# A change to a kernel

A Trainium2 kernel in raw Bass. Each change is traced through the code before it is run; then its result is given, and at the end why.

## The inputs

From the reference program:

~~~python
kernel_name = 'mk_adaln_attn_ffn_d1_seqx_r8_3b5f33'
~~~

The reference program's inputs, by name, type and shape:

~~~text
x: float32 [32, 128, 128]
cond_512: float32 [32, 64]
L0_cond_weight: float32 [128, 128]
L0_cond_bias: float32 [128]
L0_cond_affine_w: float32 [128, 64]
L0_cond_affine_b: float32 [128]
L0_attn_Wq: float32 [128, 1024]
L0_attn_Wk: float32 [128, 256]
L0_attn_Wv: float32 [128, 256]
L0_attn_Wpost: float32 [1024, 128]
L0_cond2_k_aff_w: float32 [128, 64]
L0_cond2_k_aff_b: float32 [128]
L0_cond2_k_w: float32 [128, 128]
L0_cond2_k_b: float32 [128]
L0_cond2_o_aff_w: float32 [128, 64]
L0_cond2_o_aff_b: float32 [128]
L0_cond2_o_w: float32 [128, 128]
L0_cond2_o_b: float32 [128]
L0_ffn_gate_w: float32 [8, 128]
L0_ffn_W1: float32 [8, 128, 128]
L0_ffn_b1: float32 [8, 128]
L0_ffn_W2: float32 [8, 128, 128]
L0_ffn_b2: float32 [8, 128]
~~~

## The kernel

This version passes the check below. Parts that the changes do not touch are left out, as marked.

~~~python
from contextlib import ExitStack
import numpy as np
import concourse.bass as bass
from concourse import mybir
F32 = mybir.dt.float32
BF16 = mybir.dt.bfloat16
I32 = mybir.dt.int32
ALU = mybir.AluOpType
ACT = mybir.ActivationFunctionType
AX = mybir.AxisListType
P = 128
BATCH = 32
TOKENS = BATCH * P
COND = 64
GROUPS, HPG, KEY = 4, 4, 64
HEADS = GROUPS * HPG
PAIRS = GROUPS // 2
# ... lines 18 to 20 left out
EXPERTS = 8
CAP = int(1.25 * TOKENS / EXPERTS)
QUAD = 4
# ... lines 24 to 28 left out
EARLY, RECENT = range(BATCH - QUAD), range(BATCH - QUAD, BATCH)
LOOP_FROM, LOOP_TO = 4, BATCH - 2
def build(nc, xT, condT, aff_wT, aff_b, mod_wT, mod_b, wq, wk, wv, wpost, gate_wT,
          w1, b1T, w2, b2, out):
    ctx = ExitStack()
    with ctx:
        def sb(name, shape, dt=F32):
            return ctx.enter_context(nc.sbuf_tensor(name, shape, dt))
        def pb(name, shape, dt=F32):
            return ctx.enter_context(nc.psum_tensor(name, shape, dt))
        def sem(name):
            return ctx.enter_context(nc.semaphore(name))
        x_all = sb("x_all", [P, TOKENS])
        tok_all = sb("tok_all", [P, TOKENS])
        acc_all = sb("acc_all", [P, BATCH, P])
# ... lines 44 to 51 stand in the diff
        cond_sb = sb("cond_sb", [COND, BATCH])
        affw_sb = sb("affw_sb", [COND, 3, P])
        affb_sb = sb("affb_sb", [P, 3])
        modw_sb = sb("modw_sb", [P, 3, P])
        modb_sb = sb("modb_sb", [P, 3])
        wq_sb = sb("wq_sb", [P, HEADS * KEY])
        wk_sb = sb("wk_sb", [P, GROUPS * KEY])
        wv_sb = sb("wv_sb", [P, GROUPS * KEY])
# ... lines 60 to 65 left out
        style = sb("style", [P, 3, BATCH])
        demod = sb("demod", [P, 3, BATCH])
# ... lines 68 to 72 left out
        newton = sb("newton", [P, 3, BATCH])
        xs = sb("xs", [P, 2, P])
        y_raw = sb("y_raw", [P, P])
        yT = sb("yT", [P, P])
        qT = sb("qT", [P, 2, PAIRS, HPG, P])
        q16 = sb("q16", [P, 2, PAIRS, HPG, P], BF16)
# ... lines 79 to 86 stand in the diff
        attT = sb("attT", [P, CHUNKS, P])
        x1s = sb("x1s", [P, P])
        kxT = sb("kxT", [P, P])
        kx2 = sb("kx2", [P, 2, 2 * P])
        pair = sb("pair", [P, SHIFTS, P])
        score = sb("score", [P, MH, 2 * MH])
# ... lines 93 to 100 left out
        mix = sb("mix", [P, P])
        mixT = sb("mixT", [P, P])
# ... lines 103 to 126 left out
        bank_s = pb("bank_s", [P, HPG, P])
        bank_t = [pb(f"bank_t{i}", [P, HPG, P]) for i in range(2)]
        bank_a = [pb(f"bank_a{i}", [P, 512]) for i in range(2)]
        misc = [pb(f"misc{i}", [P, QUAD, P]) for i in range(3)]
# ... lines 131 to 135 left out
        s_ld_mod, s_ld_modw, s_ld_x0, s_ld_x, s_ld_qkv = (sem("ld_mod"), sem("ld_modw"), sem("ld_x0"),
                                                         sem("ld_x"), sem("ld_qkv"))
        s_ld_post, s_ld_ffn = sem("ld_post"), sem("ld_ffn")
        s_out = sem("out_written")
        s_const, s_blank, s_zero, s_warm = sem("const"), sem("blank"), sem("zero"), sem("warm")
        s_style_mm, s_style, s_sq, s_power_mm = sem("style_mm"), sem("style"), sem("sq"), sem("power_mm")
        s_power, s_root, s_demod = sem("power"), sem("root"), sem("demod")
        s_xs, s_y_mm, s_y_raw, s_yT, s_xy = sem("xs"), sem("y_mm"), sem("y_raw"), sem("yT"), sem("xy")
        s_q_mm, s_q, s_kv_mm, s_k, s_v = sem("q_mm"), sem("q"), sem("kv_mm"), sem("k"), sem("v")
        s_q16, s_k16 = sem("q16"), sem("k16")
# ... lines 146 to 152 stand in the diff
        s_pair, s_score, s_twice, s_mirror = sem("pair"), sem("score"), sem("twice"), sem("mirror")
        s_hmax, s_shifted, s_weight = sem("hmax"), sem("shifted"), sem("weight")
        s_hden, s_hrden, s_lo, s_hi = sem("hden"), sem("hrden"), sem("lo"), sem("hi")
        s_msum, s_mix, s_mixT_mm, s_mixT = sem("msum"), sem("mix"), sem("mixT_mm"), sem("mixT")
        s_o_mm, s_tok, s_log_mm, s_log = sem("o_mm"), sem("tok"), sem("log_mm"), sem("log")
        s_rt, s_rt_exp, s_cnt_mm, s_gT_mm, s_gT = sem("rt"), sem("rt_exp"), sem("cnt_mm"), sem("gT_mm"), sem("gT")
        s_b2_mm, s_b2 = sem("b2_mm"), sem("b2")
        s_gate_now, s_w2_now, s_b1 = sem("gate_now"), sem("w2_now"), sem("b1")
        s_w1, s_h_mm, s_h, s_e_mm = sem("w1"), sem("h_mm"), sem("h"), sem("e_mm")
        s_e = sem("e")
        ROUTE_STEPS = {}
        def n(b):
            return b + 1
        def need(eng, s, v):
            if not (isinstance(v, int) and v <= 0):
# ... lines 168 to 188 stand in the diff
            with eng.Fori(LOOP_FROM // 2, LOOP_TO // 2) as two:
                slot(two * 2, 0)
                slot(two * 2 + 1, 1)
            for s in range(LOOP_TO, BATCH + 3):
                slot(s, s % 2)
        def s_is(s, number):
            return isinstance(s, int) and s == number
        def late(s):
# ... lines 197 to 204 stand in the diff
            V = nc.vector
# ... lines 206 to 216 stand in the diff
            dve.wait_ge(s_ld_modw, 16)
            V.tensor_tensor(modw_sq[:, :, :], modw_sb[:, :, :], modw_sb[:, :, :], ALU.mult).then_inc(s_sq, 1)
            dve.wait_ge(s_style, 3)
            V.tensor_tensor(style_sq[:, :, :], style[:, :, :], style[:, :, :], ALU.mult).then_inc(s_sq, 1)
            dve.wait_ge(s_power_mm, 1)
            V.tensor_scalar(power[:, :, :], misc[1][:, 0, 0:3 * BATCH].rearrange("p (m b) -> p m b", m=3),
                            EPS, None, ALU.add).then_inc(s_power, 1)
            dve.wait_ge(s_root, 1)
            V.reciprocal(inv_root[:, :, :], root[:, :, :]).then_inc(s_demod, 1)
            dve.wait_ge(s_demod, 1)
            V.tensor_tensor(newton[:, :, :], inv_root[:, :, :], inv_root[:, :, :], ALU.mult).then_inc(s_demod, 1)
            dve.wait_ge(s_demod, 2)
            V.tensor_tensor(newton[:, :, :], newton[:, :, :], power[:, :, :], ALU.mult).then_inc(s_demod, 1)
            dve.wait_ge(s_demod, 3)
            V.tensor_scalar(newton[:, :, :], newton[:, :, :], -0.5, 1.5, ALU.mult, ALU.add).then_inc(s_demod, 1)
            dve.wait_ge(s_demod, 4)
            V.tensor_tensor(demod[:, :, :], newton[:, :, :], inv_root[:, :, :], ALU.mult).then_inc(s_demod, 1)
            dve.wait_ge(s_zero, 4)
            dve.wait_ge(s_owned, 3)
# ... lines 236 to 243 stand in the diff
                V.reciprocal(recip_den[:, g % 2, :].unsqueeze(2), att_bank(g)[:, :, KEY:KEY + 1]).then_inc(s_rden, 1)
            def normalise(s, g):
                need(dve, s_attT_mm, 2 * n(s - 1))
                dve.wait_ge(s_rden, 4 * s + g + 1)
                V.tensor_tensor(att[:, HPG * g:HPG * (g + 1), :], att_bank(g)[:, :, 0:KEY],
                                recip_den[:, g % 2, :].unsqueeze(2).to_broadcast([P, HPG, KEY]),
                                ALU.mult).then_inc(s_att, 1)
# ... lines 251 to 271 left out
            def second_choice(tiles, exps):
# ... lines 273 to 275 left out
                step(V.scalar_tensor_tensor(out=rs, in0=fi, scalar=-2.0, in1=gt, op0=ALU.mult, op1=ALU.add))
                step(V.tensor_reduce(top, rs, AX.X, ALU.max))
                step(V.tensor_tensor(cd, rs, over_e(top), ALU.is_equal))
                step(V.tensor_tensor(cd, cd, over_t(rank8, tiles), ALU.mult))
                step(V.tensor_reduce(key_, cd, AX.X, ALU.max))
                step(V.tensor_tensor(ch, over_t(rank8, tiles), over_e(key_), ALU.is_equal))
                step(V.tensor_tensor(ch, ch, fi, ALU.add))
            def slot(s, j):
# ... lines 284 to 294 stand in the diff
                    V.tensor_tensor(mix_lo[:, :, :].rearrange("p r (h e) -> p r h e", e=MD),
                                    weight[:, jd, 0:MH // 2, :].unsqueeze(3).to_broadcast([P, MH // 2, MH, MD]),
                                    bass.AP(kx2, jd * 2 * P, [[4 * P, P], [MD, MH // 2], [MD, MH], [1, MD]]),
                                    ALU.mult).then_inc(s_lo, 1)
                if D:
                    V.tensor_reduce(h_den[:, :], weight[:, jd, :, :].rearrange("p r h -> p h r"), AX.X,
                                    ALU.add).then_inc(s_hden, 1)
                    dve.wait_ge(s_lo, 4 * d + 1)
                    V.tensor_tensor(mix_lo[:, 0:4, :], mix_lo[:, 0:4, :], mix_lo[:, 4:8, :], ALU.add).then_inc(s_lo, 1)
                if C:
                    dve.wait_ge(s_post_mm, n(c))
                    dve.wait_ge(s_xy, n(c))
                    V.tensor_tensor(x_all[:, col(c)], misc[2][:, 0, :], x_all[:, col(c)], ALU.add).then_inc(s_x1T, 1)
                if D:
# ... lines 309 to 311 left out
                    V.tensor_tensor(mix_lo[:, 0:2, :], mix_lo[:, 0:2, :], mix_lo[:, 2:4, :], ALU.add).then_inc(s_lo, 1)
                    dve.wait_ge(s_lo, 4 * d + 3)
                    V.tensor_tensor(mix_lo[:, 0, :], mix_lo[:, 0, :], mix_lo[:, 1, :], ALU.add).then_inc(s_lo, 1)
                def mixed():
                    if D:
                        dve.wait_ge(s_lo, 4 * d + 4)
                        dve.wait_ge(s_hi, 4 * d + 4)
                        V.tensor_tensor(mix_sum[:, :], mix_lo[:, 0, :], mix_hi[:, 0, :], ALU.add).then_inc(s_msum, 1)
# ... lines 320 to 322 left out
                        V.tensor_tensor(mix[:, :].rearrange("p (h e) -> p h e", e=MD),
                                        mix_sum[:, :].rearrange("p (h e) -> p h e", e=MD),
                                        h_rden[:, :].unsqueeze(2).to_broadcast([P, MH, MD]), ALU.mult).then_inc(s_mix, 1)
                def head_scores():
                    if H:
                        dve.wait_ge(s_pair, n(h))
                        need(dve, s_shifted, n(h - 1))
                        V.tensor_reduce(score[:, 0:SHIFTS, 0:MH], pair[:, :, :].rearrange("p r (h e) -> p r h e", e=MD),
                                        AX.X, ALU.add).then_inc(s_score, 1)
# ... lines 332 to 335 left out
                    if H:
                        dve.wait_ge(s_twice, n(h))
                        top = MH // 2 - 1
                        V.tensor_reduce(score[:, SHIFTS:MH, 0:MH],
                                        bass.AP(score, top * (2 * MH - 1) + MH,
                                                [[2 * MH * MH, P], [-(2 * MH - 1), top], [1, MH], [1, 1]]),
                                        AX.X, ALU.max).then_inc(s_mirror, 1)
# ... lines 343 to 352 left out
                if late(s):
                    head_scores()
                    mixed()
                    if s == BATCH + 2:
                        second_choice(EARLY, 1)
                else:
                    mixed()
                    head_scores()
                if s_is(s, BATCH + 1):
# ... lines 362 to 398 stand in the diff
            second_choice(RECENT, 2)
            ROUTE_STEPS["count"] = step(V.tensor_reduce(count[:, :], chosen[:, :, :].rearrange("p t e -> p e t"),
                                                        AX.X, ALU.add))
            step(V.tensor_reduce(r_key[:, :], gates[:, :, :], AX.X, ALU.add))
            step(V.reciprocal(r_max[:, :], r_key[:, :]))
            step(V.tensor_tensor(gates[:, :, :], gates[:, :, :], over_e(r_max[:, :]), ALU.mult))
            step(V.tensor_tensor(gates[:, :, :], gates[:, :, :], chosen[:, :, :], ALU.mult))
            dve.wait_ge(s_cnt_mm, 1)
            step(V.tensor_scalar(keep[:, :], misc[0][:, 0, 0:EXPERTS], float(CAP), None, ALU.is_le))
# ... lines 408 to 425 left out
            for q in range(QUADS):
                dve.wait_ge(s_b2_mm, q + 1)
                t = acc_all[:, q * QUAD:(q + 1) * QUAD, :]
                V.tensor_tensor(t, t, bank_b[q % len(bank_b)], ALU.add).then_inc(s_b2, 1)
            dve.wait_ge(s_b2, QUADS)
            with dve.Fori(0, runs) as k:
                with dve.Fori(0, QUADS // 2) as two:
                    q = two * 2
                    for i in range(2):
                        dve.wait_ge(s_gate_now, k + 1)
                        dve.wait_ge(s_e_mm, k * QUADS + q + i + 1)
                        for t in range(QUAD):
# ... lines 438 to 440 left out
                            V.scalar_tensor_tensor(out=row, in0=bank_e[i][:, t, :], scalar=gate, in1=row,
                                                   op0=ALU.mult, op1=ALU.add).then_inc(s_e, 1)
        @block.sync
        def _(sp):
# ... lines 445 to 447 left out
            sp.dma_start(modw_sb[:, :, :], mod_wT).then_inc(s_ld_modw, 16)
            half = TOKENS // 2
# ... lines 450 to 453 left out
            sp.dma_start(x_all[:, QUAD * P:half], xT[:, QUAD * P:half]).then_inc(s_ld_x, 16)
            sp.dma_start(x_all[:, half:TOKENS], xT[:, half:TOKENS]).then_inc(s_ld_x, 16)
# ... lines 456 to 460 left out
            sp.wait_ge(s_zero, 2)
# ... lines 462 to 471 left out
        def _(pe):
            mm = nc.tensor.matmul
            pe.wait_ge(s_ld_mod, 64)
            for m in range(3):
                last = mm(misc[0][:, 0, m * BATCH:(m + 1) * BATCH], affw_sb[:, m, :], cond_sb[:, :],
                          start=(m == 0), stop=True, skip_group_check=True)
            last.then_inc(s_style_mm, 1)
            pe.wait_ge(s_sq, 2)
            for m in range(3):
                last = mm(misc[1][:, 0, m * BATCH:(m + 1) * BATCH], modw_sq[:, m, :], style_sq[:, m, :],
                          start=(m == 0), stop=True, skip_group_check=True)
            last.then_inc(s_power_mm, 1)
# ... lines 484 to 493 stand in the diff
                    last = mm(bank_s[:, w, :], q16[rows, j, g // 2, w, :], k16[rows, j, g // 2, :],
                              start=(w == 0), stop=True, skip_group_check=True)
# ... lines 496 to 504 stand in the diff
                        rows = slice(KEY * half, KEY * (half + 1))
                        last = mm(bank_t[half][:, w:w + 2, :], kT[rows, j, p, :], qT[rows, j, p, w:w + 2, :],
                                  start=False, stop=True, skip_group_check=True)
                        if w == HPG - 2:
                            last.then_inc(s_t_mm, 1)
            def attend(s, j, g):
                pe.wait_ge(s_prob, 4 * s + g + 1)
                need(pe, s_att, 4 * s + g - 1)
                for w in range(HPG):
                    last = mm(att_bank(g)[:, w, :], prob[:, g % 2, w, :], v1[:, j, g, :],
# ... lines 515 to 521 stand in the diff
                last.then_inc(s_q_mm, 1)
            def att_transpose(b, half):
                pe.wait_ge(s_att, 4 * b + 2 * half + 2)
                for c in range(4 * half, 4 * half + 4):
                    last = nc.tensor.transpose(misc[1 + half][:, c % 4, :],
                                               att[:, 2 * c:2 * c + 2, :].rearrange("p h e -> p (h e)"),
                                               ident[:, :])
                last.then_inc(s_attT_mm, 1)
            early_ends = (0, 6, 10, 15, 20, 24, len(EARLY))
            parts_early = [EARLY[a:b] for a, b in zip(early_ends, early_ends[1:])]
# ... lines 532 to 537 stand in the diff
                              skip_group_check=True)
                last.then_inc(s_log_mm, 1)
            def x1_transpose(quads):
                pe.wait_ge(s_x1T, BATCH)
                for q in quads:
                    need(pe, s_x1n, q - 3)
                    for t in range(QUAD):
                        last = nc.tensor.transpose(bank_x[q % 4][:, t, :], x_all[:, col(q * QUAD + t)], ident[:, :])
                    last.then_inc(s_x1n_mm, 1)
            def slot(s, j):
                a, c, h, d = s + 1, s - 1, s - 2, s - 3
                A, B, C, H, D = has(a), has(s), has(c), has(h), has(d)
                ja = 1 - j
# ... lines 551 to 574 stand in the diff
                    pe.wait_ge(s_attT, 2 * n(c))
                    for k in range(CHUNKS):
# ... lines 577 to 641 stand in the diff
            slots(pe, slot)
            pe.wait_ge(s_log, 2)
            pe.wait_ge(s_rt, ROUTE_STEPS["count"])
            mm(misc[0][:, 0, 0:EXPERTS], ones[:, :], count[:, :], start=True, stop=True).then_inc(s_cnt_mm, 1)
            x1_transpose(range(QUADS // 2, QUADS))
            pe.wait_ge(s_rt, ROUTE_STEPS["gates"])
            for i in range(2):
                src = gates[:, i * 16:(i + 1) * 16, :].rearrange("p t e -> p (t e)")
                last = nc.tensor.transpose(misc[1][:, i, :], src, ident[:, :])
            last.then_inc(s_gT_mm, 1)
# ... lines 652 to 663 left out
            def output(k, q, i):
# ... lines 665 to 667 left out
                for t in range(QUAD):
                    last = mm(bank_e[i][:, t, :], hT[:, i, t * P:(t + 1) * P],
                              w2_run[:, bass.ds(k, 1), :].rearrange("p a f -> p (a f)"),
                              start=(t == 0), stop=True, skip_group_check=True)
                last.then_inc(s_e_mm, 1)
            pe.wait_ge(s_tok, BATCH)
# ... lines 674 to 689 left out
        def _(act):
            def f(out_, in_, func=ACT.Copy, **kw):
                return nc.scalar.activation(out_, in_, func, **kw)
            act.wait_ge(s_zero, 1)
# ... lines 694 to 697 left out
            gains = (1.0 / COND ** 0.5, 1.0, 1.0)
            for m in range(3):
                f(style[:, m, :], misc[0][:, 0, m * BATCH:(m + 1) * BATCH], ACT.Identity,
                  bias=affb_sb[:, m:m + 1], scale=gains[m]).then_inc(s_style, 1)
            act.wait_ge(s_power, 1)
# ... lines 703 to 709 stand in the diff
                f(prob[:, g % 2, :, :], bank_t[g % 2][:, :, :], ACT.Exp, scale=KEY_SCALE).then_inc(s_prob, 1)
            def copy_q(b, j, half):
# ... lines 712 to 718 stand in the diff
                f(attT[:, 4 * half:4 * half + 4, :], misc[1 + half][:, :, :]).then_inc(s_attT, 1)
            def route_exp(tiles):
                act.wait_ge(s_rt, ROUTE_STEPS["exp", tiles[0]])
                f(gates[:, tiles[0]:tiles[-1] + 1, :], rest[:, tiles[0]:tiles[-1] + 1, :], ACT.Exp).then_inc(s_rt_exp, 1)
            def copy_logits(tiles, products):
                act.wait_ge(s_log_mm, products)
                bank = bank_s if tiles[0] in EARLY else misc[0]
                cols = slice(tiles[0] * EXPERTS, (tiles[-1] + 1) * EXPERTS)
                f(logits[:, tiles[0]:tiles[-1] + 1, :].rearrange("p t e -> p (t e)"),
                  bank[:, :, :].rearrange("p w f -> p (w f)")[:, cols]).then_inc(s_log, 1)
# ... lines 729 to 732 left out
            def narrow_q(b, j, half):
                act.wait_ge(s_q, 2 * b + half + 1)
                need(act, s_s_mm, 4 * n(b - 2))
                f(q16[:, j, half, :, :], qT[:, j, half, :, :]).then_inc(s_q16, 1)
            def slot(s, j):
                a, c, h, d = s + 1, s - 1, s - 2, s - 3
                A, B, C, H, D = has(a), has(s), has(c), has(h), has(d)
                ja, jc, jh, jd = 1 - j, 1 - j, j, 1 - j
                def head_weights():
                    if H:
                        act.wait_ge(s_shifted, n(h))
                        need(act, s_mix, n(h - 2))
                        need(act, s_hi, 4 * n(h - 2))
                        f(weight[:, jh, :, :], shifted[:, :, :], ACT.Exp, scale=MIX_SCALE).then_inc(s_weight, 1)
                if late(s):
                    head_weights()
                if s_is(s, BATCH + 1):
# ... lines 750 to 763 stand in the diff
                    act.wait_ge(s_demod, 5)
# ... lines 765 to 821 stand in the diff
            route_exp(RECENT)
            copy_x1(range(QUADS))
            act.wait_ge(s_gT_mm, 1)
            f(gatesT[:, :, :], misc[1][:, 0:2, :]).then_inc(s_gT, 1)
            def set_expert(k, e):
                f(gate_run[:, bass.ds(k, 1), :].rearrange("p a t -> p (a t)"),
                  gates[:, :, bass.ds(e, 1)].rearrange("p t a -> p (t a)")).then_inc(s_gate_now, 1)
                f(w2_run[:, bass.ds(k, 1), :], w2_sb[:, bass.ds(e, 1), :]).then_inc(s_w2_now, 1)
            def set_hidden(e):
                f(b1_now[:, :], b1_sb[:, bass.ds(e, 1)]).then_inc(s_b1, 1)
                f(w1_now[:, :], w1_sb[:, bass.ds(e, 1), :].rearrange("p a f -> p (a f)")).then_inc(s_w1, 1)
            def relu(count, i):
                act.wait_ge(s_h_mm, count)
                f(hT[:, i, :], bank_t[i][:, :, :].rearrange("p t f -> p (t f)"), ACT.Relu,
                  bias=b1_now[:, :]).then_inc(s_h, 1)
# ... lines 837 to 845 left out
            with act.Fori(0, runs) as k:
# ... lines 847 to 852 left out
                act.wait_ge(s_demod, 5)
                set_hidden(e)
                act.wait_ge(s_b1, k + 2)
                for i in range(2):
                    relu(k * QUADS + (QUADS + 1 + i), i)
        @block.gpsimd
# ... lines 859 to 874 stand in the diff
                A, B, C, H, D = has(a), has(s), has(c), has(h), has(d)
                ja, jc, jh, jd = 1 - j, 1 - j, j, 1 - j
                def xs_of(b, jb):
                    need(pool, s_y_mm, n(b - 2))
                    pool.wait_ge(s_style, 3)
                    G.tensor_tensor(xs[:, jb, :], x_all[:, col(b)],
                                    style[:, 0, bass.ds(b, 1)].to_broadcast([P, P]), ALU.mult).then_inc(s_xs, 1)
                if D:
                    pool.wait_ge(s_weight, n(d))
                    need(pool, s_msum, n(d - 1))
                    G.tensor_tensor(mix_hi[:, :, :].rearrange("p r (h e) -> p r h e", e=MD),
                                    weight[:, jd, MH // 2:MH, :].unsqueeze(3).to_broadcast([P, MH // 2, MH, MD]),
                                    bass.AP(kx2, jd * 2 * P + MD * MH // 2,
                                            [[4 * P, P], [MD, MH // 2], [MD, MH], [1, MD]]),
                                    ALU.mult).then_inc(s_hi, 1)
                    for i, r in enumerate((4, 2, 1)):
# ... lines 891 to 910 stand in the diff
                    G.tensor_tensor(pair[:, :, :],
                                    bass.AP(kx2, jc * 2 * P, [[4 * P, P], [0, SHIFTS], [1, P]]),
                                    bass.AP(kx2, jc * 2 * P, [[4 * P, P], [MD, SHIFTS], [1, P]]),
                                    ALU.mult).then_inc(s_pair, 1)
                if isinstance(s, int) and s == -2:
                    pool.wait_ge(s_ld_x0, 16)
                if isinstance(s, int) and s + 2 == QUAD:
# ... lines 918 to 920 left out
                if isinstance(s, int) and s == 0:
                    for e in range(EXPERTS):
                        G.memset(index8[:, e:e + 1], float(e))
                        last = G.memset(rank8[:, e:e + 1], float(EXPERTS - e))
                    last.then_inc(s_const, 1)
                    pool.wait_ge(s_const, 3)
# ... lines 927 to 955 left out
~~~

## The check

Each version is built for the chip and then run in the instruction-level simulator with its race detector on. The run must end, and the outputs must be finite and agree with the reference within bounds. A version can fail by a data race, a semaphore race, a deadlock, NaN or inf, wrong values, a read of memory that it has not written, or a refusal by the build. The simulator fills memory that was never written with NaN and refuses most reads of bytes that still belong to an earlier tile. The race detector takes semaphore waits and drains, with what follows from them, as order. Queue order serves between TensorE's matmuls and transposes, except in the row-tile case below; on another engine it does not order a compute instruction's write after an earlier compute instruction's read, whatever the distance. It also counts as data races, when nothing orders them, two engines on one PSUM bank and 32-partition quadrant, reads included; two matmuls from different row tiles of one tiling mode into one bank and quadrant; and two Pool instructions in which different Q7 cores both read or both write the same 16 partitions, the cores being counted from each operand's start partition. A wait on an engine's compute instruction covers its earlier compute instructions. Most reads of SBUF or PSUM bytes last written under another tensor's name are refused, padding included.

## Change 1, to the kernel above

~~~diff
--- before.py
+++ after.py
@@ -44,8 +44,8 @@
         logits = sb("logits", [P, BATCH, EXPERTS])
         ident = sb("ident", [P, P])
         ones = sb("ones", [P, P])
-        own_head = sb("own_head", [P, HEADS])
-        own_w = sb("own_w", [P, HPG])
+        ident16 = sb("ident16", [P, P], BF16)
+        own_head = sb("own_head", [P, PAIRS, 2, HPG])
         own_g = sb("own_g", [P, GROUPS])
         g_rows = sb("g_rows", [P, GROUPS, P], BF16)
         neg_diag = sb("neg_diag", [P, 2, HPG, P], BF16)
@@ -79,8 +79,7 @@
         kT = sb("kT", [P, 2, PAIRS, P])
         k16 = sb("k16", [P, 2, PAIRS, P], BF16)
         v1 = sb("v1", [P, 2, GROUPS, KEY + 1])
-        row_max = sb("row_max", [P, P])
-        neg_max = sb("neg_max", [P, P])
+        row_max = sb("row_max", [P, HPG, P], BF16)
         prob = sb("prob", [P, 2, HPG, P])
         recip_den = sb("recip_den", [P, 2, HPG])
         att = sb("att", [P, HEADS, KEY])
@@ -146,7 +145,7 @@
         s_s_mm, s_max, s_t_mm, s_prob = sem("s_mm"), sem("max"), sem("t_mm"), sem("prob")
         s_av_mm, s_rden, s_att = sem("av_mm"), sem("rden"), sem("att")
         s_neg_mm, s_neg = sem("neg_mm"), sem("neg")
-        s_own, s_owned = sem("own"), sem("owned")
+        s_owned = sem("owned")
         s_attT_mm, s_attT = sem("attT_mm"), sem("attT")
         s_post_mm, s_x1T, s_x1s, s_kx_mm, s_kxT = sem("post_mm"), sem("x1T"), sem("x1s"), sem("kx_mm"), sem("kxT")
         s_kxn_mm, s_kx2, s_x1n_mm, s_x1n = sem("kxn_mm"), sem("kx2"), sem("x1n_mm"), sem("x1n")
@@ -168,21 +167,6 @@
                 eng.wait_ge(s, v)
         def has(b):
             return not isinstance(b, int) or 0 <= b < BATCH
-        def bank_users(bank, s):
-            a, c, h, d = s + 1, s - 1, s - 2, s - 3
-            return ((("q0", a, [(s_q, 2 * a + 1)]), ("q1", a, [(s_q, 2 * a + 2)]),
-                     ("kv", a, [(s_v, n(a)), (s_k, n(a))]), ("y", a + 1, [(s_y_raw, n(a + 1))])),
-                    (("att0", c, [(s_attT, 2 * c + 1)]), ("neg", s, [(s_neg, n(s))]), ("kx", c, [(s_kxT, n(c))]),
-                     ("kxn", c, [(s_kx2, n(c))]), ("o", d, [(s_tok, n(d))])),
-                    (("att1", c, [(s_attT, 2 * c + 2)]), ("post", c, [(s_x1T, n(c))]), ("mix", d, [(s_mixT, n(d))])))[bank]
-        def bank_free(eng, bank, s, use):
-            now = bank_users(bank, s)
-            at = [u[0] for u in now].index(use)
-            for _, b, readers in (*reversed(now[:at]), *reversed(bank_users(bank, s - 1))):
-                if has(b):
-                    for sm, v in readers:
-                        eng.wait_ge(sm, v)
-                    return
         def slots(eng, slot):
             for s in range(-2, LOOP_FROM):
                 slot(s, s % 2)
@@ -197,8 +181,8 @@
             return isinstance(s, int) and s > BATCH
         def col(b):
             return bass.ds(b * P, P)
-        def qkv_bank(b, use):
-            return misc[("q0", "q1", "kv").index(use)] if s_is(b, 0) else misc[0]
+        def max_row(g):
+            return KEY * (g % 2) + HPG * (g // 2)
         block = ctx.enter_context(nc.Block())
         @block.vector
         def _(dve):
@@ -206,11 +190,10 @@
             V.memset(ones[:, :], 1.0).then_inc(s_zero, 1)
             V.memset(b2_rows[:, :, :], 0.0).then_inc(s_zero, 1)
             V.memset(v1[:, :, :, :], 1.0).then_inc(s_zero, 1)
-            V.memset(row_max[:, :], 0.0).then_inc(s_zero, 1)
+            V.memset(row_max[:, :, :], 0.0).then_inc(s_zero, 1)
             dve.wait_ge(s_const, 2)
-            V.tensor_reduce(own_w[:, :], own_head[:, :].rearrange("p (g w) -> p w g", w=HPG), AX.X,
-                            ALU.add).then_inc(s_owned, 1)
-            V.tensor_reduce(own_g[:, :], own_head[:, :].rearrange("p (g w) -> p g w", w=HPG), AX.X,
+            V.tensor_copy(ident16[:, :], ident[:, :]).then_inc(s_owned, 1)
+            V.tensor_reduce(own_g[:, :], own_head[:, :, :, :].rearrange("p i h w -> p (i h) w"), AX.X,
                             ALU.add).then_inc(s_owned, 1)
             dve.wait_ge(s_owned, 2)
             V.tensor_copy(g_rows[:, :, :], own_g[:, :].unsqueeze(2).to_broadcast([P, GROUPS, P])).then_inc(s_owned, 1)
@@ -236,8 +219,8 @@
             def group_max(s, g):
                 dve.wait_ge(s_s_mm, 4 * s + g + 1)
                 need(dve, s_neg_mm, n(s - 1))
-                V.tensor_reduce(row_max[:, KEY + HPG * g:KEY + HPG * (g + 1)], bank_s[:, :, :], AX.X,
-                                ALU.max).then_inc(s_max, 1)
+                V.tensor_reduce(bass.AP(row_max, max_row(g), [[HPG * P, P], [P + 1, HPG]]).unsqueeze(2),
+                                bank_s[:, :, :], AX.X, ALU.max).then_inc(s_max, 1)
             def invert(s, g):
                 dve.wait_ge(s_av_mm, 4 * s + g + 1)
                 need(dve, s_att, 4 * s + g - 1)
@@ -284,11 +267,11 @@
                 a, c, h, d = s + 1, s - 1, s - 2, s - 3
                 A, B, C, H, D = has(a), has(s), has(c), has(h), has(d)
                 ja, jc, jh, jd = 1 - j, 1 - j, j, 1 - j
-                if B:
-                    group_max(s, 3)
                 if A:
                     dve.wait_ge(s_yT, n(a))
                     V.tensor_tensor(x_all[:, col(a)], x_all[:, col(a)], yT[:, :], ALU.add).then_inc(s_xy, 1)
+                if B:
+                    group_max(s, 3)
                 if D:
                     dve.wait_ge(s_weight, n(d))
                     need(dve, s_mix, n(d - 1))
@@ -362,37 +345,28 @@
                     dve.wait_ge(s_log, 1)
                     dve.wait_ge(s_const, 3)
                     first_choice(EARLY)
-                if A:
-                    dve.wait_ge(s_k, n(a))
-                    need(dve, s_s_mm, 4 * n(a - 2))
-                    V.tensor_copy(k16[:, ja, :, :], kT[:, ja, :, :]).then_inc(s_k16, 1)
                 if B:
                     invert(s, 0)
-                if B:
                     normalise(s, 0)
-                if B:
                     invert(s, 1)
-                if A:
-                    group_max(a, 0)
-                if B:
                     normalise(s, 1)
-                if A:
-                    group_max(a, 1)
-                if B:
-                    invert(s, 2)
-                if B:
-                    normalise(s, 2)
-                if A:
-                    group_max(a, 2)
-                if B:
-                    invert(s, 3)
-                if B:
-                    normalise(s, 3)
                 if has(a + 1):
                     dve.wait_ge(s_y_raw, n(a + 1))
                     need(dve, s_kv_mm, n(a))
                     need(dve, s_xy, n(a))
                     V.tensor_scalar(yT[:, :], y_raw[:, :], CLAMP, -CLAMP, ALU.min, ALU.max).then_inc(s_yT, 1)
+                if A:
+                    group_max(a, 0)
+                if B:
+                    invert(s, 2)
+                    normalise(s, 2)
+                if A:
+                    group_max(a, 1)
+                if B:
+                    invert(s, 3)
+                    normalise(s, 3)
+                if A:
+                    group_max(a, 2)
             slots(dve, slot)
             dve.wait_ge(s_log, 2)
             first_choice(RECENT)
@@ -484,10 +458,12 @@
             pe.wait_ge(s_power, 1)
             pe.wait_ge(s_const, 1)
             pe.wait_ge(s_owned, 3)
-            pe.wait_ge(s_blank, 3)
+            pe.wait_ge(s_zero, 4)
             pe.wait_ge(s_ld_qkv, 48)
             def scores(s, j, g):
                 need(pe, s_max, 4 * s + g)
+                if g == 0:
+                    need(pe, s_neg, s)
                 pe.wait_ge(s_q16, 2 * s + g // 2 + 1)
                 rows = slice(KEY * (g % 2), KEY * (g % 2 + 1))
                 for w in range(HPG):
@@ -496,9 +472,10 @@
                 last.then_inc(s_s_mm, 1)
             def scores_t(s, j, p):
                 need(pe, s_prob, 4 * s + 2 * p)
-                pe.wait_ge(s_own, n(s))
+                pe.wait_ge(s_neg, n(s))
                 for half in range(2):
-                    mm(bank_t[half][:, :, :], g_rows[:, 2 * p + half, :], neg_diag[:, j, :, :],
+                    rows = slice(KEY * half, KEY * (half + 1))
+                    mm(bank_t[half][:, :, :], g_rows[rows, 2 * p + half, :], neg_diag[rows, j, :, :],
                        start=True, stop=True, skip_group_check=True)
                 for w in range(0, HPG, 2):
                     for half in range(2):
@@ -515,7 +492,7 @@
                               start=(w == 0), stop=True, skip_group_check=True)
                 last.then_inc(s_av_mm, 1)
             def queries(b, half):
-                bank = qkv_bank(b, ("q0", "q1")[half])
+                bank = misc[half]
                 for c in range(4 * half, 4 * half + 4):
                     last = mm(bank[:, c % 4, :], wq_sb[:, c * P:(c + 1) * P], yT[:, :],
                               start=(c % 4 == 0), stop=True, skip_group_check=True)
@@ -532,6 +509,8 @@
             def gate_logits(tiles):
                 bank = bank_s if tiles[0] in EARLY else misc[0]
                 pe.wait_ge(s_tok, tiles[-1] + 1)
+                if tiles[0] == EARLY[0]:
+                    pe.wait_ge(s_neg, BATCH)
                 for b in tiles:
                     last = mm(bank[:, :, :].rearrange("p w f -> p (w f)")[:, b * EXPERTS:(b + 1) * EXPERTS],
                               tok_all[:, col(b)], gate_sb[:, :], start=(b in (EARLY[0], RECENT[0])), stop=True,
@@ -551,24 +530,32 @@
                 if s_is(s, BATCH + 2):
                     gate_logits(RECENT[:-1])
                 if C:
-                    bank_free(pe, 1, s, "att0")
+                    need(pe, s_q, 2 * n(c) + 2 if A else 0)
                     att_transpose(c, 0)
+                if A:
+                    pe.wait_ge(s_yT, n(a))
+                    queries(a, 0)
                 if B:
                     scores(s, j, 3)
                 if C:
-                    bank_free(pe, 2, s, "att1")
+                    if isinstance(s, int) and c > 0:
+                        pe.wait_ge(s_x1T, c)
+                        pe.wait_ge(s_kx2, c)
+                    if has(d - 1):
+                        need(pe, s_tok, d)
                     att_transpose(c, 1)
                 if s_is(s, BATCH):
                     gate_logits(parts_early[2])
                 if A:
-                    pe.wait_ge(s_yT, n(a))
-                    queries(a, 0)
-                if B:
-                    bank_free(pe, 1, s, "neg")
+                    if C:
+                        pe.wait_ge(s_attT, 2 * c + 1)
+                    queries(a, 1)
+                if B:
                     pe.wait_ge(s_max, 4 * s + 4)
-                    nc.tensor.transpose(misc[1][:, 0, :], row_max[:, :], ident[:, :]).then_inc(s_neg_mm, 1)
-                if s_is(s, BATCH - 1):
-                    gate_logits(parts_early[0])
+                    for w in range(HPG):
+                        last = mm(bank_s[:, w, :], row_max[:, w, :], ident16[:, :],
+                                  start=(w == 0), stop=True, skip_group_check=True)
+                    last.then_inc(s_neg_mm, 1)
                 if C:
                     if isinstance(s, int) and c == 0:
                         pe.wait_ge(s_ld_post, 32)
@@ -577,65 +564,66 @@
                         last = mm(misc[2][:, 0, :], wpost_sb[:, k, :], attT[:, k, :],
                                   start=(k == 0), stop=(k == CHUNKS - 1))
                     last.then_inc(s_post_mm, 1)
+                if s_is(s, BATCH - 1):
+                    gate_logits(parts_early[0])
                 if s_is(s, BATCH):
                     gate_logits(parts_early[3])
                 if B:
                     scores_t(s, j, 0)
                 if A:
-                    if not s_is(a, 0):
-                        bank_free(pe, 0, s, "q1")
-                    queries(a, 1)
-                if C:
-                    bank_free(pe, 1, s, "kx")
-                    pe.wait_ge(s_x1s, n(c))
-                    mm(misc[1][:, 0, :], modw_sb[:, 1, :], x1s[:, :], start=True, stop=True).then_inc(s_kx_mm, 1)
-                if s_is(s, BATCH):
-                    gate_logits(parts_early[4])
-                if C:
-                    pe.wait_ge(s_kxT, n(c))
-                    nc.tensor.transpose(misc[1][:, 0, :], kxT[:, :], ident[:, :]).then_inc(s_kxn_mm, 1)
-                if D:
-                    bank_free(pe, 2, s, "mix")
-                    pe.wait_ge(s_mix, n(d))
-                    nc.tensor.transpose(misc[2][:, 0, :], mix[:, :], ident[:, :]).then_inc(s_mixT_mm, 1)
-                if s_is(s, BATCH):
-                    gate_logits(parts_early[5])
-                if B:
-                    attend(s, j, 0)
-                if s_is(s, BATCH - 1):
-                    gate_logits(parts_early[1])
-                if A:
-                    if not s_is(a, 0):
-                        bank_free(pe, 0, s, "kv")
-                    bank = qkv_bank(a, "kv")
+                    pe.wait_ge(s_q, 2 * a + 1)
+                    bank = misc[0]
                     for i in range(2):
                         mm(bank[:, i, :], wk_sb[:, i * P:(i + 1) * P], yT[:, :],
                            start=(i == 0), stop=True, skip_group_check=True)
                     mm(bank[:, 2:4, :].rearrange("p a f -> p (a f)"), yT[:, :], wv_sb[:, :], start=False,
                        stop=True, skip_group_check=True).then_inc(s_kv_mm, 1)
+                if C:
+                    pe.wait_ge(s_x1s, n(c))
+                    mm(misc[2][:, 1, :], modw_sb[:, 1, :], x1s[:, :], start=True, stop=True).then_inc(s_kx_mm, 1)
+                if s_is(s, BATCH):
+                    gate_logits(parts_early[4])
+                if B:
+                    attend(s, j, 0)
+                if s_is(s, BATCH - 1):
+                    gate_logits(parts_early[1])
+                if B:
+                    attend(s, j, 1)
+                if C:
+                    pe.wait_ge(s_kxT, n(c))
+                    nc.tensor.transpose(misc[2][:, 2, :], kxT[:, :], ident[:, :]).then_inc(s_kxn_mm, 1)
+                if has(a + 1):
+                    if A:
+                        pe.wait_ge(s_v, n(a))
+                        pe.wait_ge(s_k16, n(a))
+                    pe.wait_ge(s_xs, n(a + 1))
+                    mm(misc[0][:, 0, :], modw_sb[:, 0, :], xs[:, j, :], start=True, stop=True).then_inc(s_y_mm, 1)
                 if D:
-                    bank_free(pe, 1, s, "o")
-                    pe.wait_ge(s_mixT, n(d))
-                    mm(misc[1][:, 0, :], modw_sb[:, 2, :], mixT[:, :], start=True, stop=True).then_inc(s_o_mm, 1)
-                if B:
-                    attend(s, j, 1)
+                    need(pe, s_mixT, d)
+                    pe.wait_ge(s_mix, n(d))
+                    nc.tensor.transpose(misc[2][:, 3, :], mix[:, :], ident[:, :]).then_inc(s_mixT_mm, 1)
+                if s_is(s, BATCH):
+                    gate_logits(parts_early[5])
                 if B:
                     scores_t(s, j, 1)
                 if A:
                     pe.wait_ge(s_k16, n(a))
                     scores(a, ja, 0)
+                if D:
+                    pe.wait_ge(s_mixT, n(d))
+                    if C:
+                        pe.wait_ge(s_x1T, n(c))
+                    else:
+                        need(pe, s_tok, d)
+                    mm(misc[2][:, 0, :], modw_sb[:, 2, :], mixT[:, :], start=True, stop=True).then_inc(s_o_mm, 1)
+                if B:
+                    attend(s, j, 2)
                 if A:
                     scores(a, ja, 1)
                 if B:
-                    attend(s, j, 2)
+                    attend(s, j, 3)
                 if A:
                     scores(a, ja, 2)
-                if B:
-                    attend(s, j, 3)
-                if has(a + 1):
-                    bank_free(pe, 0, s, "y")
-                    pe.wait_ge(s_xs, n(a + 1))
-                    mm(misc[0][:, 0, :], modw_sb[:, 0, :], xs[:, j, :], start=True, stop=True).then_inc(s_y_mm, 1)
                 if s_is(s, BATCH + 2):
                     gate_logits(RECENT[-1:])
                     x1_transpose(range(QUADS // 2))
@@ -703,7 +691,6 @@
             f(root[:, :, :], power[:, :, :], ACT.Sqrt).then_inc(s_root, 1)
             act.wait_ge(s_demod, 5)
             act.wait_ge(s_zero, 4)
-            act.wait_ge(s_blank, 3)
             def exp_scores(s, g):
                 act.wait_ge(s_t_mm, 4 * s + g + 1)
                 need(act, s_av_mm, 4 * s + g - 1)
@@ -712,7 +699,7 @@
                 act.wait_ge(s_q_mm, 2 * b + half + 1)
                 need(act, s_t_mm, 4 * n(b - 2))
                 need(act, s_q16, n(b - 2))
-                f(qT[:, j, half, :, :], qkv_bank(b, ("q0", "q1")[half])[:, :, :]).then_inc(s_q, 1)
+                f(qT[:, j, half, :, :], misc[half][:, :, :]).then_inc(s_q, 1)
             def copy_att(b, half):
                 need(act, s_post_mm, n(b - 1))
                 act.wait_ge(s_attT_mm, 2 * b + half + 1)
@@ -750,14 +737,19 @@
                     route_exp(EARLY)
                 if C:
                     copy_att(c, 0)
+                if A:
+                    copy_q(a, ja, 0)
+                if C:
                     copy_att(c, 1)
+                if A:
+                    narrow_q(a, ja, 0)
                 if B:
                     act.wait_ge(s_neg_mm, n(s))
-                    need(act, s_own, n(s - 1))
-                    f(neg_max[KEY:KEY + HEADS, :], misc[1][KEY:KEY + HEADS, 0, :], scale=-1.0).then_inc(s_neg, 1)
-                if A:
-                    copy_q(a, ja, 0)
-                    narrow_q(a, ja, 0)
+                    need(act, s_t_mm, 4 * n(s - 2))
+                    f(neg_diag[:, j, :, :], bank_s[:, :, :], scale=-1.0).then_inc(s_neg, 1)
+                if A:
+                    copy_q(a, ja, 1)
+                    narrow_q(a, ja, 1)
                 if C:
                     act.wait_ge(s_x1T, n(c))
                     need(act, s_kx_mm, n(c - 1))
@@ -765,57 +757,52 @@
                     f(x1s[:, :], x_all[:, col(c)], scale=style[:, 1, bass.ds(c, 1)]).then_inc(s_x1s, 1)
                 if B:
                     exp_scores(s, 0)
+                    exp_scores(s, 1)
+                if A:
+                    act.wait_ge(s_kv_mm, n(a))
+                    need(act, s_t_mm, 4 * n(a - 2))
+                    f(kT[:, ja, :, :], misc[0][:, 0:2, :]).then_inc(s_k, 1)
                 if C:
                     act.wait_ge(s_kx_mm, n(c))
                     need(act, s_kxn_mm, n(c - 1))
                     act.wait_ge(s_demod, 5)
-                    f(kxT[:, :], misc[1][:, 0, :], ACT.Identity, scale=demod[:, 1, bass.ds(c, 1)],
+                    f(kxT[:, :], misc[2][:, 1, :], ACT.Identity, scale=demod[:, 1, bass.ds(c, 1)],
                       bias=modb_sb[:, 1:2]).then_inc(s_kxT, 1)
                 if A:
-                    copy_q(a, ja, 1)
-                if B:
-                    exp_scores(s, 1)
+                    need(act, s_s_mm, 4 * n(a - 2))
+                    f(k16[:, ja, :, :], misc[0][:, 0:2, :]).then_inc(s_k16, 1)
+                    need(act, s_av_mm, 4 * n(a - 2))
+                    f(v1[:, ja, :, 0:KEY],
+                      misc[0][:, 2:4, :].rearrange("p a (g e) -> p (a g) e", e=KEY)).then_inc(s_v, 1)
                 if C:
                     act.wait_ge(s_kxn_mm, n(c))
                     need(act, s_lo, 4 * n(c - 2))
                     need(act, s_hi, 4 * n(c - 2))
                     f(kx2[:, jc, :].rearrange("p (r f) -> p r f", r=2),
-                      misc[1][:, 0:1, :].to_broadcast([P, 2, P])).then_inc(s_kx2, 1)
-                if D:
-                    act.wait_ge(s_mixT_mm, n(d))
-                    need(act, s_o_mm, n(d - 1))
-                    act.wait_ge(s_style, 3)
-                    f(mixT[:, :], misc[2][:, 0, :], scale=style[:, 2, bass.ds(d, 1)]).then_inc(s_mixT, 1)
-                if A:
-                    act.wait_ge(s_kv_mm, n(a))
-                    need(act, s_t_mm, 4 * n(a - 2))
-                    need(act, s_k16, n(a - 2))
-                    f(kT[:, ja, :, :], qkv_bank(a, "kv")[:, 0:2, :]).then_inc(s_k, 1)
-                if A:
-                    narrow_q(a, ja, 1)
-                if s_is(s, BATCH):
-                    copy_logits(EARLY, 6)
-                if not late(s):
-                    head_weights()
-                if A:
-                    need(act, s_av_mm, 4 * n(a - 2))
-                    f(v1[:, ja, :, 0:KEY],
-                      qkv_bank(a, "kv")[:, 2:4, :].rearrange("p a (g e) -> p (a g) e", e=KEY)).then_inc(s_v, 1)
-                if B:
-                    exp_scores(s, 2)
-                if D:
-                    act.wait_ge(s_o_mm, n(d))
-                    act.wait_ge(s_demod, 5)
-                    f(tok_all[:, col(d)], misc[1][:, 0, :], ACT.Identity, scale=demod[:, 2, bass.ds(d, 1)],
-                      bias=modb_sb[:, 2:3]).then_inc(s_tok, 1)
-                if B:
-                    exp_scores(s, 3)
+                      misc[2][:, 2:3, :].to_broadcast([P, 2, P])).then_inc(s_kx2, 1)
                 if has(a + 1):
                     act.wait_ge(s_y_mm, n(a + 1))
                     need(act, s_yT, n(a))
                     act.wait_ge(s_demod, 5)
                     f(y_raw[:, :], misc[0][:, 0, :], ACT.Identity, scale=demod[:, 0, bass.ds(a + 1, 1)],
                       bias=modb_sb[:, 0:1]).then_inc(s_y_raw, 1)
+                if D:
+                    act.wait_ge(s_mixT_mm, n(d))
+                    need(act, s_o_mm, n(d - 1))
+                    act.wait_ge(s_style, 3)
+                    f(mixT[:, :], misc[2][:, 3, :], scale=style[:, 2, bass.ds(d, 1)]).then_inc(s_mixT, 1)
+                if s_is(s, BATCH):
+                    copy_logits(EARLY, 6)
+                if not late(s):
+                    head_weights()
+                if B:
+                    exp_scores(s, 2)
+                    exp_scores(s, 3)
+                if D:
+                    act.wait_ge(s_o_mm, n(d))
+                    act.wait_ge(s_demod, 5)
+                    f(tok_all[:, col(d)], misc[2][:, 0, :], ACT.Identity, scale=demod[:, 2, bass.ds(d, 1)],
+                      bias=modb_sb[:, 2:3]).then_inc(s_tok, 1)
                 if s_is(s, BATCH + 2):
                     copy_logits(RECENT, 8)
             slots(act, slot)
@@ -859,16 +846,14 @@
         def _(pool):
             G = nc.gpsimd
             G.memset(ident[:, :], 0.0).then_inc(s_blank, 1)
-            G.memset(own_head[:, :], 0.0).then_inc(s_blank, 1)
+            G.memset(own_head[:, :, :, :], 0.0).then_inc(s_blank, 1)
             pool.wait_ge(s_blank, 2)
             G.affine_select(out=ident[:, :], in_=ident[:, :], compare_op=ALU.not_equal, fill=1.0, base=0,
                             pattern=[[-1, P]], channel_multiplier=1).then_inc(s_const, 1)
-            G.affine_select(out=own_head[:, :], in_=own_head[:, :], compare_op=ALU.not_equal, fill=1.0, base=-KEY,
-                            pattern=[[-1, HEADS]], channel_multiplier=1).then_inc(s_const, 1)
+            G.affine_select(out=own_head[:, :, :, :], in_=own_head[:, :, :, :], compare_op=ALU.not_equal, fill=1.0,
+                            base=0, pattern=[[-HPG, PAIRS], [-KEY, 2], [-1, HPG]],
+                            channel_multiplier=1).then_inc(s_const, 1)
             pool.wait_ge(s_const, 2)
-            G.memset(neg_diag[:, :, :, :], 0.0).then_inc(s_blank, 1)
-            pool.wait_ge(s_blank, 3)
-            pool.wait_ge(s_owned, 3)
             pool.wait_ge(s_style, 3)
             def slot(s, j):
                 a, c, h, d = s + 1, s - 1, s - 2, s - 3
@@ -891,20 +876,6 @@
                         pool.wait_ge(s_hi, 4 * d + i + 1)
                         G.tensor_tensor(mix_hi[:, 0:r, :], mix_hi[:, 0:r, :], mix_hi[:, r:2 * r, :],
                                         ALU.add).then_inc(s_hi, 1)
-                if B:
-                    pool.wait_ge(s_neg, n(s))
-                    pool.wait_ge(s_const, 2)
-                    rows = slice(KEY, KEY + HEADS)
-                    if D:
-                        pool.wait_ge(s_hi, 4 * n(d))
-                    else:
-                        pool.wait_ge(s_xs, n(s + 1))
-                    need(pool, s_t_mm, 4 * n(s - 2))
-                    G.tensor_tensor(neg_diag[rows, j, :, :],
-                                    neg_max[rows, :].unsqueeze(1).to_broadcast([HEADS, HPG, P]),
-                                    own_w[rows, :].unsqueeze(2).to_broadcast([HEADS, HPG, P]),
-                                    ALU.mult).then_inc(s_own, 1)
-                    pool.wait_ge(s_own, n(s))
                 if C:
                     pool.wait_ge(s_kx2, n(c))
                     need(pool, s_score, n(c - 1))
~~~

### Trace

1. The hunks, in order.
- Buffers: `own_head` becomes [P,2,2,4]. `ident16` (bf16) is added. `row_max` becomes bf16 [P,4,128]. `own_w`, `neg_max` and `s_own` go.
- `bank_users`, `bank_free` and `qkv_bank` are removed, `max_row` is added.
- DVE: new constants, a diagonal `group_max`, a reordered slot, and the `k16` copy removed.
- PE: prologue waits; `scores` waits on `s_neg`; `scores_t` uses 64-row operands; queries go to `misc[half]`; the neg matmul goes into `bank_s`; post, kx, kxn, mix and o all go into `misc[2]`; kv and y go into `misc[0]`.
- ACT: writes `neg_diag` from `bank_s` and `k16` from `misc[0]`, and the slot is reordered.
- Pool: a new `affine_select` pattern; the `neg_diag` memset and product are removed, with their waits.

2. Values of the max path. `max_row(g)` gives 0, 64, 4, 68. The AP step `P + 1` puts head w at `row_max[:, w, max_row(g)+w]`, with largest offset 68+3·129 = 455 < 512. The neg matmul gives `bank_s[m, w, q] = row_max[q, w, m]`, non-zero only at m = max_row(g)+w. The select fills where p = 4i+64h+w, so `own_g` index (i h) = 2i+h matches g. In `scores_t`, group `2p+half` has its rows inside `KEY*half..KEY*(half+1)`. ACT writes all of `neg_diag[:, j]` before `s_neg`, so the lost memset is not needed. The values agree.

3. Constants. `ident16` is written after `s_const>=2`, and PE waits `s_owned>=3`. `row_max` is zeroed by increment 4 of `s_zero`, which PE now awaits. `s_blank` reaches 2 and the waits on 3 are gone.

4. `bank_s`. Is the neg matmul kept apart from DVE reads? It waits `s_max>=4s+4`, the last `group_max` of batch s. ACT reads after `s_neg_mm>=n(s)`. `scores(a,ja,0)` has `need(pe, s_neg, a)` = n(s), for example 1 at s=0. `gate_logits(parts_early[0])` at s=31 waits `s_neg>=32`. Row tiles alternate in `bank_s` (g=0 rows 0–63, g=1 rows 64–127), and `need(pe, s_max, 4*s+g)` lies between them. These waits close the bank.

5. `bank_t`. The neg matmul for half 0 now uses row tile 0 into `bank_t[0]`, and half 1 uses row tile 64 into `bank_t[1]`, as do the kT matmuls. In `scores_t` each bank keeps one row tile.

6. `misc[0]` and `misc[1]`.
- `queries(a,0)` waits `s_yT>=n(a)`. That follows `s_y_raw>=n(a)`, the ACT read of y, which comes after the k, k16 and v reads on ACT.
- kv waits `s_q>=2a+1`, and y waits `s_v` and `s_k16` at n(a).
- `att_transpose(c,0)` waits `s_q>=2n(c)+2` = 2s+2, which is `copy_q(s,1)` of the previous slot (s=1: 4).
- `queries(a,1)` waits `s_attT>=2c+1`.
- At s=31 and s=32 the `s_q` wait is 0. At s=31 the last reader of `misc[1]` is `copy_q(31,1)` in slot 30. PE's `scores(31,·,2)` in slot 30 waited `s_q16>=64`, and `narrow_q` waits `s_q>=64`, so the order follows transitively.

7. `misc[2]`, one bank. The PE order in a slot is att1 (all four blocks), post [0], kx [1], kxn [2], mix [3], o [0]. The Trainium skill, "PSUM — Partial Sum Buffer", states that two engines on one bank and quadrant collide even at disjoint columns. Every PE write therefore has to be ordered against every ACT or DVE read of the bank.
- post waits `s_attT>=2n(c)`, which covers the att1 read.
- kx waits `s_x1s>=n(c)`, and that ACT instruction waited `s_x1T>=n(c)`, the DVE read of post.
- kxn waits `s_kxT>=n(c)`, the ACT read of kx.
- att1 waits `s_tok>=d`, the last ACT read of the previous slot.
- o waits `s_mixT>=n(d)`, which on ACT follows the `kx2` copy and covers it.

8. The mix transpose, `nc.tensor.transpose(misc[2][:, 3, :], mix...)`. Is it ordered after ACT's `f(kx2[:, jc, :]..., misc[2][:, 2:3, :]...).then_inc(s_kx2, 1)` of the same slot? The ACT order in the slot is kT, kxT, k16, v1, kx2, y_raw, mixT. PE's waits between kxn and mix are:
- `s_v>=n(a)` and `s_k16>=n(a)`, ACT instructions that come before the `kx2` copy;
- `s_xs>=n(a+1)`;
- `need(pe, s_mixT, d)`, the mixT of the previous slot;
- `s_mix>=n(d)`.

9. First trip with C and D: s=3, c=2, d=0, a=4. The `kx2` copy raises `s_kx2` to 3. PE waits `s_v>=5`, `s_k16>=5`, `s_xs>=6` and `s_mix>=1`, and `need(s_mixT, 0)` emits nothing. The only PE wait on `s_kx2` in this slot is `>=c` = 2, the previous slot's copy.

10. Does `s_mix>=1` imply it? DVE's `mixed()` of slot 3 waits `s_lo>=4` and `s_hi>=4`. The Pool `mix_hi` chain stands before `pool.wait_ge(s_kx2, n(c))` of slot 3, so it carries only `s_kx2>=2`. In a slot that is not late, `mixed()` runs before `head_scores()`, and `head_scores` concerns h=1, whose `s_pair>=2` carries `s_kx2>=2`. `group_max(3,3)` and the `s_yT`, `s_weight` and `s_post_mm` waits all refer to work before the copy. Lines 320–322 are left out.

11. Does `s_xs>=6` imply it? The call site of `xs_of` is left out (lines 918 onward). The printed order of the Pool slot is the D block, then the C block with `pool.wait_ge(s_kx2, n(c))`, then the tests `s == -2` → `s_ld_x0` and `s + 2 == QUAD`. These tests guard the load of x for batch s+2, and they stand after the C block with no `xs_of` call before them. So batch s+2 = a+1 is produced after them in slot s. At s=3 Pool waits `s_kx2>=3` before it issues xs(5), which raises `s_xs` to 6. PE waits for that before y and so before mix. This closes the suspicion wherever `has(a+1)` holds, that is s ≤ 29, the loop trips included. Deadlock check: the `kx2` copy needs only `s_kxn_mm`, issued earlier on PE, plus older `s_lo` and `s_hi`.

12. The tail. At s=30, a+1 = 32, so the y block and its `s_xs` wait are absent, while C (c=29) and D (d=27) hold. PE runs kxn, then `need(s_mixT, 27)` and `s_mix>=28`, then the mix transpose into `misc[2][:, 3, :]`. ACT's `kx2` copy for c=29 (`s_kx2` to 30) reads `misc[2][:, 2:3, :]` after `s_kxn_mm>=30`. `s_mix>=28` comes from `mixed()` in slot 30, which by step 10 carries only `s_kx2>=29`. The earlier PE waits (`s_prob>=122` for `attend(30,1)`, `s_kxT>=30`) name ACT instructions before the copy. In the other direction the copy does not wait on `s_mixT_mm`. A PE write and an ACT read of one bank on all quadrants are unordered. Slots 31 and 32 repeat this. The old code held kxn in `misc[1]` and mix in `misc[2]`, so the pair is new.

13. Remaining places.
- `k16` on ACT waits `s_s_mm>=4n(a-2)` before it overwrites.
- The `yT` clamp keeps its `s_kv_mm` and `s_xy` waits.
- `group_max` waits `s_neg_mm>=n(s-1)` before it rewrites `row_max`.
- The removed Pool waits on `s_hi` and `s_xs` separated Pool instructions. The remaining ones all span 128 partitions from partition 0.
- The bf16 output of a max reduce might meet a builder check; the Trainium skill does not say.
- SBUF shrinks or stays level: +256 B and +1024 B against −512 B and −512 B, about +0.25 KiB.

14. Weighing. The values, constants and counts agree, and no wait cycle was found. The missing order between the mix transpose and the `kx2` read is structural at s=30, 31 and 32, so the detector should report it on any schedule. A build refusal would come earlier but rests on no printed rule. The forecast is a PSUM bank race on `misc[2]`.

Verdict before the run: it fails with a data race (chance of passing: 12 in 100).

### Result

The version failed with a data race.

~~~text
PsumBankConflict: PSUM bank conflict (core 0): Activation READ(misc2) and the earlier PE WRITE(misc2) both use PSUM bank 7, partitions 0-31, and nothing orders them: the earlier instruction is PE instruction #2459 and engine Activation is only synchronized with PE instructions through #2458.
Prior Instruction I-2005 :  PE Matmult wait:S[mix]>=28 out=[dt.float32@misc2_set+384:[[512, 128], [1, 128]]] in=[dt.float32@ident_set:[[128, 128], [1, 128]], dt.float32@mix_set:[[128, 128], [1, 128]]] start_tensor_calc=True stop_tensor_calc=True is_transpose=True tile_size=(128, 128) tile_position=(0, 0)  update:S[mixT_mm]++1
Current Instruction I-2965 : ACT Activation wait:S[hi]>=112 out=[dt.float32@kx2_set+256:[[512, 128], [1, 256]]] in=[dt.float32@misc2_set+256:[[512, 128], [0, 2], [1, 128]], 0, 1, 0] func=ActivationFunctionType.Copy  update:S[kx2]++1
~~~

## Trying a fix

Step 12 found it: the mix transpose (PE #2459, `S[mix]>=28`, `misc2`+384) and ACT's `kx2` read (`misc2`+256, `S[hi]>=112`) at s=30. PE must await `s_kx2`. At s=33, without C, that transpose likewise likely lacks `s_tok>=30` against slot 32's `tok_all` read.

~~~diff
--- before.py
+++ after.py
@@ -601,4 +601,8 @@
                 if D:
                     need(pe, s_mixT, d)
+                    if C:
+                        pe.wait_ge(s_kx2, n(c))
+                    else:
+                        need(pe, s_tok, d)
                     pe.wait_ge(s_mix, n(d))
                     nc.tensor.transpose(misc[2][:, 3, :], mix[:, :], ident[:, :]).then_inc(s_mixT_mm, 1)
~~~

With C, PE waits for the same slot's `kx2` copy, which needs `s_kxn_mm` from an earlier PE instruction and `s_lo`, `s_hi` at 4*n(d), which `s_mix>=n(d)` already needs. Without C, `s_tok>=d` names the previous slot's last ACT read. Neither wait closes a cycle, and no count or space changes. What remains is a fault further on, in the tail or the left-out expert part; a pass is likely. Chance of passing: 83 in 100.

The patched version passed the check.

The run confirms that the wait on `s_kx2` closes the reported pair; the patched version was not run on a chip. It cures the fault and keeps the layout. PE can no longer issue the mix transpose before the copy ends, and that overlap was not allowed on one bank. The `s_tok` branch was not tested alone, and its need at s=33 rests on left-out lines. It makes the `need(pe, s_tok, d)` before the o product redundant.

## Why change 1 failed

The check and the Trainium skill, "PSUM — Partial Sum Buffer", give the rule: two engines may not use one bank and quadrant at once, even at different columns. Before the change the `kx2` copy read `misc[1]`, apart from mix in `misc[2]`, and `bank_free` made PE wait for each bank's last reader. A chip is harmed when the accesses overlap in time: that page reports `PSUM_COLLISION` and mostly wrong data for colliding readers.

The trace in hindsight. Step 12 decided it, with the right pair and slot. Step 13 is false in "SBUF shrinks or stays level": the tensors grow by 256 + 1024 − 512 − 512 − 16 (`own_w`) = 240 B per partition, without effect on the outcome. Step 11 rested on a guess at the left-out `xs_of` call; the first report coming at s=30 and not at s=3 agrees with it. Step 10 left lines 320–322 of `mixed()` open, and the message shows that they supply no order here. The build accepted the bf16 max reduce. The repeats at s=31 and s=32 are not in the message; the patched version covers them with the same wait, since C and D both hold there. Step 12 stopped at s=32. At s=33 C is absent, and with it the `s_tok` wait before `att_transpose(c, 1)`; no run shows whether left-out lines ordered that slot.

To carry over. When several products are packed into one PSUM bank at different columns, check that each TensorE write is ordered against every ScalarE or VectorE access, read or write, to that bank on the same 32-partition quadrant, and that the accesses of ScalarE and VectorE there are ordered against each other. Repeat the check in the tail slots of the pipeline, where a skipped conditional block takes its waits with it.
